# Finer-grained hand-over of the layer-2 batch norm between ScalarE, TensorE and VectorE, with an earlier first scatter hand-off in the edge phase

A Trainium2 kernel in raw Bass, reviewed for correctness before it was run.

## The reference

~~~python
import numpy as np
import jax
import jax.numpy as jnp
def _softmax(x, axis=-1):
    return jax.nn.softmax(x, axis=axis)
def _gelu(x):
    return jax.nn.gelu(x, approximate=True)
def _silu(x):
    return jax.nn.silu(x)
def _sigmoid(x):
    return jax.nn.sigmoid(x)
def _layernorm(x, axis=-1, eps=1e-05):
    m = jnp.mean(x, axis=axis, keepdims=True)
    v = jnp.var(x, axis=axis, keepdims=True)
    return (x - m) / jnp.sqrt(v + eps)
def _scatter_add(tgt, idx, src, axis=0):
    return tgt.at[idx].add(src)
def _segment_sum(src, seg, n):
    return jax.ops.segment_sum(src, seg, n)
kernel_name = 'mk_gnn_resnorm_d4_gnn_r16_a76f2f'
def setup_inputs(seed: int=0):
    np.random.seed(seed)
    _w = jnp.asarray
    def _rec_inputs():
        import jax
        import jax.numpy as jnp
        _gk = jax.random.key(seed)
        x = -0.0002117 + 1 * jax.random.normal(jax.random.fold_in(_gk, 1), (6250, 256), jnp.float32)
        src = jax.random.randint(jax.random.fold_in(_gk, 2), (100000,), 0, 6250, jnp.int32)
        dst = jnp.minimum((6250 * jax.random.uniform(jax.random.fold_in(_gk, 3), (100000,)) ** 2.0).astype(jnp.int32), 99999)
        _o = jnp.argsort(dst, stable=True)
        src = src[_o]
        dst = dst[_o]
        edge_attr_128 = -0.000128692 + 0.999872 * jax.random.normal(jax.random.fold_in(_gk, 12), (100000, 128), jnp.float32)
        edge_weight = jax.random.uniform(jax.random.fold_in(_gk, 14), (100000,), jnp.float32, 0.0, 1)
        return (x, src, dst, edge_attr_128, edge_weight)
    x, src, dst, edge_attr_128, edge_weight = _rec_inputs()
    def _L0_gnn_setup():
        import jax, jax.numpy as jnp
        import numpy as np
        N_NODES = 6250
        N_EDGES = 100000
        D_IN = 256
        D_OUT = 256
        key = jax.random.key(seed)
        k1, k2, k3, k4 = jax.random.split(key, 4)
        x = jax.random.normal(k1, (N_NODES, D_IN), dtype=jnp.float32)
        edge_index = jax.random.randint(k2, (2, N_EDGES), 0, N_NODES, dtype=jnp.int64)
        W = jax.random.normal(k3, (D_OUT, D_IN), dtype=jnp.float32) * (1.0 / np.sqrt(D_IN))
        b = jax.random.normal(k4, (D_OUT,), dtype=jnp.float32) * 0.01
        return {'x': x, 'edge_index': edge_index, 'W': W, 'b': b}
    _L0_gnn_all = _L0_gnn_setup()
    _L0_gnn_in = {k: v for k, v in _L0_gnn_all.items() if k in ('W', 'b')}
    del _L0_gnn_all
    def _L1_gnn_setup():
        import jax, jax.numpy as jnp
        import numpy as np
        N_NODES = 6250
        N_EDGES = 18750
        DIM = 256
        LN_EPS = 1e-05
        key = jax.random.key(seed)
        ks = jax.random.split(key, 4)
        scale = 1.0 / np.sqrt(DIM)
        h = jax.random.normal(ks[0], (N_NODES, DIM), dtype=jnp.float32)
        edge_index = jax.random.randint(ks[1], (2, N_EDGES), 0, N_NODES, dtype=jnp.int64)
        W1 = jax.random.normal(ks[2], (DIM, DIM), dtype=jnp.float32) * scale
        b1 = jnp.zeros((DIM,), dtype=jnp.float32)
        W2 = jax.random.normal(ks[3], (DIM, DIM), dtype=jnp.float32) * scale
        b2 = jnp.zeros((DIM,), dtype=jnp.float32)
        eps = jnp.zeros((), dtype=jnp.float32)
        gamma = jnp.ones((DIM,), dtype=jnp.float32)
        beta = jnp.zeros((DIM,), dtype=jnp.float32)
        return {'h': h, 'edge_index': edge_index, 'W1': W1, 'b1': b1, 'W2': W2, 'b2': b2, 'eps': eps, 'gamma': gamma, 'beta': beta}
    _L1_gnn_all = _L1_gnn_setup()
    _L1_gnn_in = {k: v for k, v in _L1_gnn_all.items() if k in ('W1', 'b1', 'W2', 'b2', 'eps', 'gamma', 'beta')}
    del _L1_gnn_all
    def _L2_gnn_setup():
        import jax, jax.numpy as jnp
        import numpy as np
        N = 6250
        E = 200000
        DI = 256
        DO = 256
        BN_EPS = 1e-05
        def _bn_relu(h, gamma, beta):
            mean = jnp.mean(h, axis=0)
            var = jnp.var(h, axis=0)
            hn = (h - mean) * jax.lax.rsqrt(var + BN_EPS)
            return jax.nn.relu(hn * gamma + beta)
        key = jax.random.key(seed)
        ks = jax.random.split(key, 6)
        x = jax.random.normal(ks[0], (N, DI), dtype=jnp.float32)
        edge_row = jax.random.randint(ks[1], (E,), 0, N, dtype=jnp.int32)
        edge_col = jax.random.randint(ks[2], (E,), 0, N, dtype=jnp.int32)
        edge_vals = jnp.ones((E,), dtype=jnp.float32)
        eps = jnp.zeros((1,), dtype=jnp.float32)
        W1 = jax.random.normal(ks[3], (DI, DO), dtype=jnp.float32) * 0.05
        b1 = jnp.zeros((DO,), dtype=jnp.float32)
        g1 = jnp.ones((DO,), dtype=jnp.float32)
        be1 = jnp.zeros((DO,), dtype=jnp.float32)
        W2 = jax.random.normal(ks[4], (DO, DO), dtype=jnp.float32) * 0.05
        b2 = jnp.zeros((DO,), dtype=jnp.float32)
        g2 = jnp.ones((DO,), dtype=jnp.float32)
        be2 = jnp.zeros((DO,), dtype=jnp.float32)
        return {'x': x, 'edge_row': edge_row, 'edge_col': edge_col, 'edge_vals': edge_vals, 'eps': eps, 'W1': W1, 'b1': b1, 'g1': g1, 'be1': be1, 'W2': W2, 'b2': b2, 'g2': g2, 'be2': be2}
    _L2_gnn_all = _L2_gnn_setup()
    _L2_gnn_in = {k: v for k, v in _L2_gnn_all.items() if k in ('eps', 'W1', 'b1', 'g1', 'be1', 'W2', 'b2', 'g2', 'be2')}
    del _L2_gnn_all
    def _L3_gnn_setup():
        import jax, jax.numpy as jnp
        import numpy as np
        SLOPE = 0.2
        N_NODES = 625
        N_EDGES = 20000
        D_NODE = 256
        D_EDGE = 128
        D_HID = 256
        key = jax.random.key(seed)
        ks = jax.random.split(key, 10)
        node_features = jax.random.normal(ks[0], (N_NODES, D_NODE), dtype=jnp.float32)
        edge_features = jax.random.normal(ks[1], (N_EDGES, D_EDGE), dtype=jnp.float32)
        edge_index = jax.random.randint(ks[2], (2, N_EDGES), 0, N_NODES, dtype=jnp.int64)
        def lin(k, fan_in, fan_out):
            lim = 1.0 / np.sqrt(fan_in)
            kw, kb = jax.random.split(k)
            W = jax.random.uniform(kw, (fan_in, fan_out), minval=-lim, maxval=lim, dtype=jnp.float32)
            b = jax.random.uniform(kb, (fan_out,), minval=-lim, maxval=lim, dtype=jnp.float32)
            return (W, b)
        w_W, w_b = lin(ks[3], D_NODE, D_HID)
        ew_W, ew_b = lin(ks[4], D_EDGE, D_HID)
        a_W, a_b = lin(ks[5], 3 * D_HID, 1)
        return {'node_features': node_features, 'edge_features': edge_features, 'edge_index': edge_index, 'w_W': w_W, 'w_b': w_b, 'ew_W': ew_W, 'ew_b': ew_b, 'a_W': a_W, 'a_b': a_b}
    _L3_gnn_all = _L3_gnn_setup()
    _L3_gnn_in = {k: v for k, v in _L3_gnn_all.items() if k in ('w_W', 'w_b', 'ew_W', 'ew_b', 'a_W', 'a_b')}
    del _L3_gnn_all
    return {'x': x, 'src': src, 'dst': dst, 'edge_attr_128': edge_attr_128, 'edge_weight': edge_weight, 'L0_gnn_W': _L0_gnn_in['W'], 'L0_gnn_b': _L0_gnn_in['b'], 'L1_gnn_W1': _L1_gnn_in['W1'], 'L1_gnn_b1': _L1_gnn_in['b1'], 'L1_gnn_W2': _L1_gnn_in['W2'], 'L1_gnn_b2': _L1_gnn_in['b2'], 'L1_gnn_eps': _L1_gnn_in['eps'], 'L1_gnn_gamma': _L1_gnn_in['gamma'], 'L1_gnn_beta': _L1_gnn_in['beta'], 'L2_gnn_eps': _L2_gnn_in['eps'], 'L2_gnn_W1': _L2_gnn_in['W1'], 'L2_gnn_b1': _L2_gnn_in['b1'], 'L2_gnn_g1': _L2_gnn_in['g1'], 'L2_gnn_be1': _L2_gnn_in['be1'], 'L2_gnn_W2': _L2_gnn_in['W2'], 'L2_gnn_b2': _L2_gnn_in['b2'], 'L2_gnn_g2': _L2_gnn_in['g2'], 'L2_gnn_be2': _L2_gnn_in['be2'], 'L3_gnn_w_W': _L3_gnn_in['w_W'], 'L3_gnn_w_b': _L3_gnn_in['w_b'], 'L3_gnn_ew_W': _L3_gnn_in['ew_W'], 'L3_gnn_ew_b': _L3_gnn_in['ew_b'], 'L3_gnn_a_W': _L3_gnn_in['a_W'], 'L3_gnn_a_b': _L3_gnn_in['a_b']}
def reference(x, src, dst, edge_attr_128, edge_weight, L0_gnn_W, L0_gnn_b, L1_gnn_W1, L1_gnn_b1, L1_gnn_W2, L1_gnn_b2, L1_gnn_eps, L1_gnn_gamma, L1_gnn_beta, L2_gnn_eps, L2_gnn_W1, L2_gnn_b1, L2_gnn_g1, L2_gnn_be1, L2_gnn_W2, L2_gnn_b2, L2_gnn_g2, L2_gnn_be2, L3_gnn_w_W, L3_gnn_w_b, L3_gnn_ew_W, L3_gnn_ew_b, L3_gnn_a_W, L3_gnn_a_b):
    import jax
    import jax.numpy as jnp
    def _L0_gnn_ref(x, edge_index, W, b):
        import jax, jax.numpy as jnp
        import numpy as np
        N_NODES = 6250
        N_EDGES = 100000
        D_IN = 256
        D_OUT = 256
        h = jnp.einsum('nd,od->no', x, W) + b
        row, col = (edge_index[0], edge_index[1])
        msgs = h[col]
        out = jax.ops.segment_sum(msgs, row, num_segments=h.shape[0])
        return out
    def _L1_gnn_ref(h, edge_index, W1, b1, W2, b2, eps, gamma, beta):
        import jax, jax.numpy as jnp
        import numpy as np
        N_NODES = 6250
        N_EDGES = 18750
        DIM = 256
        LN_EPS = 1e-05
        src, dst = (edge_index[0], edge_index[1])
        agg = jax.ops.segment_sum(h[src], dst, num_segments=h.shape[0])
        z = (1.0 + eps) * h + agg
        z = jax.nn.relu(z @ W1 + b1) @ W2 + b2
        r = z + h
        mu = jnp.mean(r, axis=-1, keepdims=True)
        var = jnp.mean(jnp.square(r - mu), axis=-1, keepdims=True)
        ln = (r - mu) * jax.lax.rsqrt(var + LN_EPS) * gamma + beta
        return jax.nn.relu(ln)
    def _L2_gnn_ref(x, edge_row, edge_col, edge_vals, eps, W1, b1, g1, be1, W2, b2, g2, be2):
        import jax, jax.numpy as jnp
        import numpy as np
        N = 6250
        E = 200000
        DI = 256
        DO = 256
        BN_EPS = 1e-05
        def _bn_relu(h, gamma, beta):
            mean = jnp.mean(h, axis=0)
            var = jnp.var(h, axis=0)
            hn = (h - mean) * jax.lax.rsqrt(var + BN_EPS)
            return jax.nn.relu(hn * gamma + beta)
        n = x.shape[0]
        msgs = edge_vals[:, None] * x[edge_col]
        agg = jax.ops.segment_sum(msgs, edge_row, num_segments=n)
        h = (1.0 + eps[0]) * x + agg
        h = _bn_relu(h @ W1 + b1, g1, be1)
        h = _bn_relu(h @ W2 + b2, g2, be2)
        return h
    def _L3_gnn_ref(node_features, edge_features, edge_index, w_W, w_b, ew_W, ew_b, a_W, a_b):
        import jax, jax.numpy as jnp
        import numpy as np
        SLOPE = 0.2
        N_NODES = 625
        N_EDGES = 20000
        D_NODE = 256
        D_EDGE = 128
        D_HID = 256
        N = node_features.shape[0]
        lrelu = lambda x: jax.nn.leaky_relu(x, negative_slope=SLOPE)
        h = lrelu(node_features @ w_W + w_b)
        edge_h = lrelu(edge_features @ ew_W + ew_b)
        tgt = edge_index[0]
        nbr = edge_index[1]
        h_i = h[tgt]
        h_j = h[nbr]
        e_ij = jnp.concatenate([h_i, h_j, edge_h], axis=-1) @ a_W + a_b
        seg_max = jax.ops.segment_max(e_ij, tgt, num_segments=N)
        ex = jnp.exp(e_ij - seg_max[tgt])
        seg_sum = jax.ops.segment_sum(ex, tgt, num_segments=N)
        alpha = ex / seg_sum[tgt]
        msg = alpha * h_j
        out = jax.ops.segment_sum(msg, tgt, num_segments=N)
        return lrelu(out)
    edge_index = jnp.stack([src, dst])
    x = _layernorm(x + _L0_gnn_ref(x, edge_index, L0_gnn_W, L0_gnn_b), axis=-1)
    x = _layernorm(x + _L1_gnn_ref(x, edge_index, L1_gnn_W1, L1_gnn_b1, L1_gnn_W2, L1_gnn_b2, L1_gnn_eps, L1_gnn_gamma, L1_gnn_beta), axis=-1)
    x = _layernorm(x + _L2_gnn_ref(x, src, dst, edge_weight, L2_gnn_eps, L2_gnn_W1, L2_gnn_b1, L2_gnn_g1, L2_gnn_be1, L2_gnn_W2, L2_gnn_b2, L2_gnn_g2, L2_gnn_be2), axis=-1)
    x = _layernorm(x + _L3_gnn_ref(x, edge_attr_128, edge_index, L3_gnn_w_W, L3_gnn_w_b, L3_gnn_ew_W, L3_gnn_ew_b, L3_gnn_a_W, L3_gnn_a_b), axis=-1)
    return x
_drawn_inputs = setup_inputs
def setup_inputs(seed=0):
    import zlib
    import numpy as np
    out = dict(_drawn_inputs(seed))
    spreads = {'L1_gnn_b1': (0.0, 0.8),
     'L1_gnn_b2': (0.0, 0.55),
     'L1_gnn_gamma': (1.0, 0.2),
     'L1_gnn_beta': (0.0, 0.1),
     'L2_gnn_b1': (0.0, 2.0),
     'L2_gnn_g1': (1.0, 0.2),
     'L2_gnn_be1': (0.0, 0.1),
     'L2_gnn_b2': (0.0, 2.0),
     'L2_gnn_g2': (1.0, 0.2),
     'L2_gnn_be2': (0.0, 0.1)}
    factors = {'edge_attr_128': 4.94, 'L3_gnn_ew_W': 5.354, 'L3_gnn_ew_b': 32.076, 'L3_gnn_a_W': 3.822}
    for name, (base, spread) in spreads.items():
        noise = np.random.default_rng([zlib.crc32(name.encode()), seed]).standard_normal(out[name].shape)
        drawn = base * np.exp(spread * noise) if base else spread * noise
        out[name] = jnp.asarray(drawn.astype(out[name].dtype))
    for name, factor in factors.items():
        out[name] = (out[name] * factor).astype(out[name].dtype)
    return out
~~~

## The kernel before

This version passed the check below.

Parts that the change does not touch are left out, as marked.

~~~python
from contextlib import ExitStack
import concourse.bass as bass
from concourse import mybir
P = 128
ALU = mybir.AluOpType
ACT = mybir.ActivationFunctionType
F32 = mybir.dt.float32
I32 = mybir.dt.int32
BF16 = mybir.dt.bfloat16
U8 = mybir.dt.uint8
AX_X = mybir.AxisListType.X
N_NODES = 6250
N_EDGES = 100000
D = 256
D_EDGE = 128
KC = D // P
T = -(-N_NODES // P)
LAST = N_NODES - (T - 1) * P
NPAD = T * P
COLS = 800
EP = N_EDGES // COLS
SLOPE = 0.2
LN_EPS = 1e-5
BN_EPS = 1e-5
G = 8
RG = 4
R = G * RG
MOST_SLOTS = (N_EDGES + T * (P - 1)) // P
ITERS = -(-MOST_SLOTS // R)
SLOTS = ITERS * R
GROUPS = SLOTS // G
RECORDS = P * SLOTS
UC = -(-SLOTS // P)
assert N_EDGES // P + 1 + T - 1 <= SLOTS
SC = 8
SG = 4
SITERS = COLS // (SC * SG)
EC = 4
ES = SC * SG // EC
AR = 4
OUT_OF_RANGE = 1 << 20
NOWHERE = 127 + P * 50000
NO_NODE = 8191
BIG = 1e30
FLOOR = -1e20
HW = D + 1
SB = 4
NB = -(-T // SB)
assert EP * COLS == N_EDGES and SB * (NB - 1) + 1 == T and NB % 2 and SITERS * SC * SG == COLS
def wait(eng, sem, n):
    if not isinstance(n, int) or n > 0:
        eng.wait_ge(sem, n)
def rounds(eng, n, body, first=True):
    if first:
        body(0)
    with eng.Fori(1 if first else 0, n) as i:
        body(i)
def batches(eng, body):
    body(0, 0, SB)
    body(1, 1, SB)
# ... lines 61 to 63 left out
    body(NB - 1, 0, 1)
def staggered(eng, ahead, behind):
    def body(b, q, nt):
        ahead(b, q, nt)
# ... lines 68 to 70 left out
    behind(NB - 1, 0, 1)
def each_batch(body):
    for b in range(NB):
        body(b, b % 2, min(SB, T - b * SB))
def gnn_program(nc, a, out):
    with ExitStack() as ctx:
        def sb(name, shape, dt=F32):
            return ctx.enter_context(nc.sbuf_tensor(name, shape, dt))
        table = [nc.dram_tensor(f"table{i}", [NPAD, HW if i == 3 else D], F32).ap() for i in range(4)]
        rec_src = nc.dram_tensor("rec_src", [RECORDS, 4], F32).ap()
        rec_dst = nc.dram_tensor("rec_dst", [RECORDS, 2], F32).ap()
        row_src = nc.dram_tensor("row_src", [P * COLS // P, P], I32).ap()
        row_dst = nc.dram_tensor("row_dst", [P * COLS // P, P], I32).ap()
        X = sb("X", [P, T, D])
        ACC = sb("ACC", [P, T * D])
        ZT = sb("ZT", [P, T * HW])
# ... lines 87 to 92 left out
        W = sb("W", [P, 2 * KC, D])
# ... lines 94 to 183 left out
        ps = ctx.enter_context(nc.psum_tensor("ps", [P, 8, 512], F32))
# ... lines 185 to 199 left out
        sem = {n: ctx.enter_context(nc.semaphore(n)) for n in names.split()}
        gathered = [ctx.enter_context(nc.semaphore(f"gathered{i}")) for i in range(RG)]
        scattered = [ctx.enter_context(nc.semaphore(f"scattered{i}")) for i in range(SG)]
        ln_var = [ctx.enter_context(nc.semaphore(f"ln_var{i}")) for i in range(5)]
        ln_ready = [ctx.enter_context(nc.semaphore(f"ln_ready{i}")) for i in range(5)]
        ln_sqrt = [ctx.enter_context(nc.semaphore(f"ln_sqrt{i}")) for i in range(5)]
        scattered2 = [ctx.enter_context(nc.semaphore(f"scattered2_{i}")) for i in range(SG)]
        attr_in = [ctx.enter_context(nc.semaphore(f"attr_in{i}")) for i in range(AR)]
        TABLE_IN = [16 * NB * (i + 1) for i in range(4)]
        WEIGHTS = [80, 160, 192, 256]
        ZB = {1: 0, 2: NB, "2b": 2 * NB}
        YB = {0: 0, 1: NB, 3: 2 * NB}
        ESTEPS = COLS // EC
        KEYS_IN = 7 * 16
        LN_PLACE = {0: 0, 2: 1, 3: 2, 4: 3}
        FILL_IN = 4 * 16
        def tiles(view, b, nt):
            return view[:, b * SB:b * SB + nt] if isinstance(b, int) else view[:, bass.ds(b * SB, nt)]
        def nodes(b, n):
            return slice(b * SB * P, b * SB * P + n) if isinstance(b, int) else bass.ds(b * (SB * P), n)
        def nodes_of(b, nt):
# ... lines 221 to 226 left out
        def _(sp):
# ... lines 228 to 261 left out
            def load_attr(i):
                for u in range(ES):
                    n = i * ES + u
                    wait(sp, sem["pay_ready"], n - (AR - 1))
                    c = bass.ds(n * EC, EC)
                    sp.dma_start(attr[0:120, u % AR, :, :], rows[0:120, c, :]).then_inc(attr_in[u % AR], 16)
                    sp.dma_start(attr[120:EP, u % AR, :, :], rows[120:EP, c, :]).then_inc(attr_in[u % AR], 16)
            rounds(sp, SITERS, load_attr)
            for k in range(SG):
                sp.wait_ge(scattered[k], 16 * SC * SITERS)
            sp.dma_start(meta_src[:, :, :], rec_src.rearrange("(l s) f -> l s f", l=P)).then_inc(sem["records_in"], 16)
            with sp.If(read_order(sp) > 0):
# ... lines 274 to 311 left out
        def _(pool):
# ... lines 313 to 315 left out
            pool.iota(iota[:, :], [[1, P]], base=0, channel_multiplier=0,
                      allow_small_or_imprecise_dtypes=True).then_inc(sem["consts"], 1)
            pool.iota(slot_no[:, :], [[1, SLOTS]], base=0, channel_multiplier=0,
                      allow_small_or_imprecise_dtypes=True).then_inc(sem["consts"], 1)
            pool.iota(lane_no[:, :], [[0, 1]], base=0, channel_multiplier=1,
                      allow_small_or_imprecise_dtypes=True).then_inc(sem["consts"], 1)
            pool.wait_ge(sem["consts"], 5)
            pool.affine_select(out=ident[:, :], in_=ident[:, :], compare_op=ALU.not_equal, fill=1.0, base=0,
# ... lines 324 to 329 left out
            def hold(held, before_this, ready, n):
                pool.wait_ge(sem[held], before_this)
                pool.wait_ge(ready, n)
                pool.tensor_tensor(token[0:1, :], token[0:1, :], token[0:1, :], ALU.add).then_inc(sem[held], 1)
            def scatter(dram, fields, held, ready, scattered):
                with pool.Fori(0, SITERS) as i:
                    for k in range(SG):
                        g = i * SG + k
                        hold(held, g + 1, sem[ready], g * 2 + 2)
                        for c in range(SC):
                            pool.indirect_dma_start(
                                dram, bass.IndirectOffsetOnAxis(ap=sidx[:, k, c:c + 1], axis=0),
                                spay[:, k, c, 0:fields], None,
                                bounds_check=record_bound, oob_is_err=False).then_inc(scattered[k], 16)
            def gather(layer):
                width = HW if layer == 3 else D
# ... lines 346 to 348 left out
                with pool.Fori(0, ITERS) as i:
                    for k in range(RG):
                        g = i * RG + (layer * GROUPS + k)
                        hold("idx_token", g + (SITERS * SG + 1), sem["idx_ready"], g + 1)
                        for j in range(G):
                            pool.indirect_dma_start(
                                ring[:, k * G + j, 0:width], None, table[layer],
                                bass.IndirectOffsetOnAxis(ap=gidx[:, k, j:j + 1], axis=0),
                                bounds_check=node_bound, oob_is_err=False).then_inc(gathered[k], 16)
            pool.wait_ge(sem["fill_in"], FILL_IN)
            scatter(rec_src, 4, "idx_token", "scat_ready", scattered)
            pool.wait_ge(sem["units_known"], 1)
            for rows, into in zip((row_src, row_dst), unit_row):
                for c in range(UC):
                    n = min(P, SLOTS - c * P)
                    pool.indirect_dma_start(into[0:n, c, :], None, rows,
                                            bass.IndirectOffsetOnAxis(ap=unit_at[0:n, c:c + 1], axis=0),
                                            bounds_check=row_bound, oob_is_err=False).then_inc(sem["units_in"], 16)
            with pool.If(read_order(pool) > 0):
                pool.wait_ge(sem["idx_token"], SITERS * SG + 1)
# ... lines 369 to 374 left out
        def _(act):
# ... lines 376 to 385 left out
            def rows0(b, q, nt):
                copy_xT(0, "y_psum", YB[0])(b, q, nt)
                wait(act, sem["y_psum"], b + 1)
                wait(act, sem["table_in"], b * 16)
                nc.scalar.copy(z1[:, 0:nt * D], psf[:, 512 * 4:512 * 4 + nt * D]).then_inc(sem["y_used"], 1)
            batches(act, rows0)
            act.wait_ge(sem["cols_in"], 16 * 12)
            act.wait_ge(sem["table_in"], TABLE_IN[0])
            act.wait_ge(sem["ew_psum"], 1)
            nc.scalar.copy(ewT, ps[:, 6, 0:D]).then_inc(sem["lin_ready"], 1)
            nc.scalar.activation(lin[:, 0:KC], col[:, A3:A3 + KC], ACT.Copy, scale=SLOPE).then_inc(sem["lin_ready"], 1)
            nc.scalar.activation(a_relu, a_relu, ACT.Copy, scale=1.0 - SLOPE).then_inc(sem["w_ready"], 1)
            act.wait_ge(sem["ew_psum"], 2)
            nc.scalar.copy(w_line, ps[:, 6, D:D + P]).then_inc(sem["w_ready"], 1)
            nc.scalar.copy(lin[:, KC:KC + 1], ps[:, 6, D + P:D + P + 1]).then_inc(sem["w_ready"], 1)
            def copy_attrT(n, u):
                wait(act, sem["attrT_psum"], n + 1)
                wait(act, sem["ez_psum"], n - 3)
                nc.scalar.copy(attrT[:, u % 4, :], ps[:, u % 2, :]).then_inc(sem["attrT_sbuf"], 1)
            def hand_scatter(n, i, fields, ready, scattered):
                for k in range(SG):
                    wait(act, scattered[k], i * (16 * SC))
                    c = bass.ds(i * (SG * SC) + k * SC, SC)
                    nc.scalar.copy(sidx[:, k, :], rec_of[n][:, c]).then_inc(sem[ready], 1)
                    nc.scalar.copy(spay[:, k, :, 0:fields], pay[n][:, c, :]).then_inc(sem[ready], 1)
            def edge_round(i, first=False, last=False):
                for u in range(ES):
                    if not (last and u == ES - 1):
                        copy_attrT(i * ES + u + 1, u + 1)
                if not first:
                    wait(act, sem["record_ready"], 1)
                    wait(act, sem["pay_ready"], i * ES)
                    hand_scatter(0, i - 1, 4, "scat_ready", scattered)
            copy_attrT(0, 0)
            edge_round(0, first=True)
            edge_round(1)
            with act.Fori(2, SITERS - 1) as i:
                edge_round(i)
            edge_round(SITERS - 1, last=True)
            act.wait_ge(sem["pay_ready"], ESTEPS)
            hand_scatter(0, SITERS - 1, 4, "scat_ready", scattered)
            with act.If(read_order(act) > 0):
                act.wait_ge(sem["record_ready"], 2)
                for k in range(SG):
                    act.wait_ge(scattered[k], 16 * SC * SITERS)
                rounds(act, SITERS, lambda i: hand_scatter(1, i, 2, "scat2_ready", scattered2))
                act.wait_ge(sem["records_dst"], 16)
            def hand_gather(layer, i):
                for k in range(RG):
                    wait(act, sem["summed"], i * R + (layer * SLOTS + (k - RG + 1) * G))
                    src = meta[layer][:, bass.ds(i * R + k * G, G), 0].bitcast(I32)
                    nc.scalar.copy(gidx[:, k, :], src).then_inc(sem["idx_ready"], 1)
            def root(n):
                def body(b, q, nt):
                    wait(act, ln_var[n], b + 1)
                    nc.scalar.activation(norms(n)[:, q, 0:nt, 9], norms(n)[:, q, 0:nt, 8], ACT.Sqrt).then_inc(ln_sqrt[n], 1)
                return body
            def normalize(n):
                def body(b, q, nt):
                    wait(act, ln_ready[n], b + 1)
                    act.sem_inc(sem["act_may"], 1)
                    for j in range(nt):
                        t = b * SB + j
                        one = slice(t, t + 1) if isinstance(t, int) else bass.ds(t, 1)
                        ins = nc.scalar.activation(X[:, one, :].rearrange("p o d -> p (o d)"),
                                                   acc3[:, one, :].rearrange("p o d -> p (o d)"), ACT.Identity,
                                                   scale=norms(n)[:, q, j, 10:11], bias=norms(n)[:, q, j, 11:12])
                    ins.then_inc(sem["rows_done"], 1)
                return body
            def init_acc(layer):
                def body(b, q, nt):
                    wait(act, sem["rows_done"], b + ((layer - 1) * NB + 1))
                    act.sem_inc(sem["act_may"], 1)
                    eps = col[:, EPS1 + layer - 1:EPS1 + layer]
                    nc.scalar.activation(tiles(accd, b, nt), tiles(X[:, :, :], b, nt), ACT.Copy,
# ... lines 461 to 472 left out
            def mlp1(b, q, nt):
                wait(act, sem["z_psum"], b + 1)
                wait(act, sem["y_psum"], b + YB[1])
                for m in range(KC):
                    nc.scalar.activation(z1[:, m * 512:m * 512 + nt * P], ps[:, 4 + m, 0:nt * P], ACT.Relu,
                                         bias=col[:, B1 + m:B1 + m + 1]).then_inc(sem["z_sbuf"], 1)
                if not isinstance(b, int) or b > 0:
                    root(1)(b - 1, 1 - q, SB)
                if not isinstance(b, int) or b + 1 < NB:
                    copy_xT(1, "z_psum", ZB[1])(b + 1, 1 - q, SB)
                if not isinstance(b, int) or b > 0:
                    root(2)(b - 1, 1 - q, SB)
                if not isinstance(b, int) or b > 1:
                    normalize(2)(b - 2, q, SB)
                    init_acc(2)(b - 2, q, SB)
            batches(act, mlp1)
            root(1)(NB - 1, 0, 1)
            root(2)(NB - 1, 0, 1)
            for b, nt in ((NB - 2, SB), (NB - 1, 1)):
                normalize(2)(b, b % 2, nt)
                init_acc(2)(b, b % 2, nt)
            def weigh(g, c0, q):
# ... lines 495 to 499 left out
                act.wait_ge(sem["weighed"], g * G + G)
                act.sem_inc(sem["scaled"], 1)
                act.sem_inc(sem["sel_ready"], 1)
            def weighted_round(i, last=False):
                for k in range(RG):
                    weigh(i * RG + k, i * R + k * G, k % 2)
                    if not last and k > 0:
                        hand_next(2, i, k - 1)
                if not last:
                    hand_next(2, i, RG - 1)
            def hand_next(layer, i, k):
                wait(act, sem["summed"], i * R + (layer * SLOTS + (k + 1) * G))
                src = meta[layer][:, bass.ds(i * R + (R + k * G), G), 0].bitcast(I32)
                nc.scalar.copy(gidx[:, k, :], src).then_inc(sem["idx_ready"], 1)
            hand_gather(2, 0)
            weighted_round(0)
            with act.Fori(1, ITERS - 1) as i:
                weighted_round(i)
            weighted_round(ITERS - 1, last=True)
            def lin2(which):
                def body(b, q, nt):
                    if which == 0 and (not isinstance(b, int) or b + 1 < NB):
                        copy_xT(2, "z_psum", ZB[2])(b + 1, 1 - q, SB)
                    wait(act, sem["z_psum"], b + (ZB[2] + which * NB + 1))
                    bcol = (L2B1, L2B2)[which]
                    for m in range(KC):
                        nc.scalar.activation(ztf[:, m, nodes(b, nt * P)], ps[:, 4 + m, 0:nt * P], ACT.Identity,
                                             bias=col[:, bcol + m:bcol + m + 1]).then_inc(sem["z_sbuf"], 1)
                return body
            def norm2(which):
                act.wait_ge(sem["bn_var"], which + 1)
                nc.scalar.activation(mv[:, :, 3], mv[:, :, 2], ACT.Sqrt).then_inc(sem["bn_sqrt"], 1)
                act.wait_ge(sem["bn_scale"], which + 1)
                for m in range(KC):
                    nc.scalar.activation(ztf[:, m, :], ztf[:, m, :], ACT.Relu, bias=mv[:, m, 6:7],
                                         scale=mv[:, m, 5:6]).then_inc(sem["bn_applied"], 1)
            copy_xT(2, "z_psum", ZB[2])(0, 0, SB)
            for which in range(2):
                batches(act, lin2(which))
                norm2(which)
            staggered(act, root(3), normalize(3))
            batches(act, copy_xT(3, "y_psum", YB[3]))
            def mask_logits(g):
                wait(act, sem["ne_ready"], g + 1)
                wait(act, sem["ev_ready"], g + 1)
                wait(act, sem["t_psum"], g)
                for j in range(G):
                    nc.scalar.activation(logit[:, j, :], other[:, j, :], ACT.Identity, scale=-BIG,
                                         bias=ev[:, j:j + 1]).then_inc(sem["mask_part"], 1)
                act.wait_ge(sem["mask_part"], g * G + G)
                act.sem_inc(sem["mask_logit"], 1)
            def exponentials(g, q):
                wait(act, sem["bias_ready"], g + 1)
                wait(act, sem["run_done"], g - 1)
                wait(act, sem["added"], g * G + (3 * SLOTS - G))
                nc.scalar.activation(corr[:, q, :], att[:, 4, :], ACT.Exp).then_inc(sem["corr_ready"], 1)
                wait(act, sem["p_psum"], g)
                for j in range(G):
                    nc.scalar.activation(probT[:, j, :], att_bank(q)[:, j * P:(j + 1) * P], ACT.Exp,
                                         bias=bias[:, q, j:j + 1], accum_out=rsum[:, q, j:j + 1]).then_inc(sem["probT_ready"], 1)
            def copy_probs(g, q):
                wait(act, sem["p_psum"], g + 1)
                wait(act, sem["summed"], g * G + (3 * SLOTS - G))
                nc.scalar.copy(sel[:, q, :, :].rearrange("p s e -> p (s e)"), att_bank(q)).then_inc(sem["sel_ready"], 1)
            def attend_round(i, last=False):
                for k in range(RG):
                    g = i * RG + k
                    if not last or k + 1 < RG:
                        exponentials(g + 1, (k + 1) % 2)
                    if not last:
                        hand_next(3, i, k)
                    if not last or k + 1 < RG:
                        copy_probs(g + 1, (k + 1) % 2)
                    if not last or k + 3 < RG:
                        mask_logits(g + 3)
            hand_gather(3, 0)
# ... lines 576 to 603 left out
        def _(pe):
            def counts(n):
# ... lines 606 to 608 left out
                if n == 1:
                    nc.tensor.matmul(ps[:, 7, 120:121], ones[:, :], unordered[:, 1:2], start=True, stop=True)
                nc.tensor.matmul(ps[:, 7, 0:T], before[:, :], small[:, min(n, 1), :], start=True, stop=True).then_inc(sem["prefix"], 1)
            def end_columns(n):
                pe.wait_ge(sem["ends_ready"], n + 1)
# ... lines 614 to 617 left out
            def slot_tiles(n):
                pe.wait_ge(sem["past_ready"], n + 1)
                h = SLOTS // 2
                nc.tensor.matmul(ps[:, 7, 0:h], ones[0:T, :], past[0:T, 0:h], start=True, stop=True).then_inc(sem["tile_psum"], 1)
                pe.wait_ge(sem["tile_ready"], 2 * n + 1)
                nc.tensor.matmul(ps[:, 7, 0:h], ones[0:T, :], past[0:T, h:], start=True, stop=True).then_inc(sem["tile_psum"], 1)
            def turn(phase, view):
                def body(b, q, nt):
# ... lines 626 to 633 left out
            def rows_out(b, nt, lhs, w0, b0, used0, bias_row=None):
# ... lines 635 to 642 left out
                mm.then_inc(sem["y_psum"], 1)
            def columns_out(b, nt, rhs, w0, batch0):
                wait(pe, sem["z_sbuf"], b * 2 + 2 * batch0)
                for m in range(KC):
# ... lines 647 to 681 left out
            def turn_attr(i, u):
                q, n = u % 2, i * ES + u
                wait(pe, attr_in[u % AR], i * (32 * ES // AR) + 32 * (u // AR + 1))
                wait(pe, sem["attrT_sbuf"], n - 1)
                for j in range(EC):
                    mm = nc.tensor.transpose(ps[:, q, j * P:(j + 1) * P], attr[:, u % AR, j, :], ident[:, :])
                mm.then_inc(sem["attrT_psum"], 1)
            def edge_z(i, u):
                q, n = u % 2, i * ES + u
                wait(pe, sem["attrT_sbuf"], n + 1)
                wait(pe, sem["pay_ready"], n - 1)
                for j in range(EC):
                    o = ps[:, 2 + 2 * q + j // 2, (j % 2) * D:(j % 2 + 1) * D]
                    nc.tensor.matmul(o, ones16, z_bias[:, 0:D], start=True, stop=False)
                    mm = nc.tensor.matmul(o, attrT[:, u % 4, j * P:(j + 1) * P], ewW[:, :], start=False, stop=True)
                mm.then_inc(sem["ez_psum"], 1)
            def edge_round(i, last=False):
                for u in range(ES):
                    if not (last and u == ES - 1):
# ... lines 701 to 737 left out
            def slot_sums(layer, g, i, k):
                wait(pe, gathered[k], i * (16 * G) + (layer * ITERS + 1) * 16 * G)
                wait(pe, sem["sel_ready"], g + (layer * GROUPS + 1))
                for j in range(G):
# ... lines 742 to 744 left out
                    nc.tensor.matmul(slot_sum(j), sel[:, k % 2, j, :], ring[:, k * G + j, 0:D],
                                     start=True, stop=True).then_inc(sem["summed"], 1)
            rounds(pe, ITERS, lambda i: aggregate(0, i))
            rounds(pe, ITERS, lambda i: aggregate(1, i), first=False)
            pe.wait_ge(sem["added"], 2 * SLOTS)
            pe.wait_ge(sem["weights_in"], WEIGHTS[1])
            turn(1, accd)(0, 0, SB)
            def mlp1(b, q, nt):
                wait(pe, sem["xT_sbuf"], b * 2 + (2 * NB + 2))
                columns_out(b, nt, lambda k: xT[:, q, k, 0:nt * P], 0, ZB[1])
                if b + 1 < NB:
                    turn(1, accd)(b + 1, 1 - q, min(SB, T - (b + 1) * SB))
                wait(pe, sem["z_sbuf"], b * 2 + 2)
                rows_out(b, nt, lambda k, j: z1[:, k * 512 + j * P:k * 512 + (j + 1) * P], KC, 6, YB[1])
            each_batch(mlp1)
            rounds(pe, ITERS, lambda i: aggregate(2, i), first=False)
            pe.wait_ge(sem["added"], 3 * SLOTS)
            pe.wait_ge(sem["weights_in"], WEIGHTS[2])
            turn(2, accd)(0, 0, SB)
            def lin2a(b, q, nt):
                if b + 1 < NB:
                    turn(2, accd)(b + 1, 1 - q, min(SB, T - (b + 1) * SB))
                wait(pe, sem["xT_sbuf"], b * 2 + (4 * NB + 2))
                columns_out(b, nt, lambda k: xT[:, q, k, 0:nt * P], 0, ZB[2])
            each_batch(lin2a)
            pe.wait_ge(sem["bn_applied"], KC)
            each_batch(lambda b, q, nt: columns_out(b, nt, lambda k: ztf[:, k, nodes(b, nt * P)], KC, ZB["2b"]))
            pe.wait_ge(sem["bn_applied"], 2 * KC)
            def turn_back(b, q, nt):
                wait(pe, sem["back_used"], b - 1)
                for j in range(nt):
                    for k in range(KC):
                        c = (j % 2) * D + k * P
                        src = ztf[:, k, nodes(b, nt * P)][:, j * P:(j + 1) * P]
                        mm = nc.tensor.transpose(ps[:, 2 * q + j // 2, c:c + P], src, ident[:, :])
                mm.then_inc(sem["back_psum"], 1)
            each_batch(turn_back)
            pe.wait_ge(sem["back_used"], NB)
            pe.wait_ge(sem["weights_in"], WEIGHTS[3])
            def node_rows(b, q, nt):
                wait(pe, sem["rows_done"], b + (2 * NB + 1))
                turn(3, X)(b, q, nt)
                wait(pe, sem["xT_sbuf"], b * 2 + (6 * NB + 2))
                rows_out(b, nt, lambda k, j: xT[:, q, k, j * P:(j + 1) * P], 0, 4, YB[3])
            each_batch(node_rows)
            pe.wait_ge(sem["s1_ready"], 1)
            nc.tensor.transpose(ps[0:T, 6, 0:P], s1[:, :], ident[:, :]).then_inc(sem["c_psum"], 1)
            pe.wait_ge(sem["c_ready"], 1)
            h = SLOTS // 2
            for j in range(2):
                nc.tensor.matmul(ps[:, 4 + j, 0:h], before[0:T, :], reset[0:T, j * h:(j + 1) * h], start=True,
                                 stop=True).then_inc(sem["c_psum"], 1)
            pe.wait_ge(sem["c_ready"], 4)
            def turn_logits(g, q):
# ... lines 799 to 812 left out
            turn_logits(2, 0)
            def attend_round(i, last=False):
                for k in range(RG):
                    g = i * RG + k
# ... lines 817 to 826 left out
        def _(dve):
# ... lines 828 to 849 left out
            link(v.tensor_copy(pay_dst[:, :, 0].bitcast(I32), key[0]))
            def tile_counts(n, which):
                link(v.tensor_scalar(ibuf, key[which], 7, None, ALU.arith_shift_right))
                link(v.tensor_copy(bucket, ibuf))
# ... lines 854 to 859 left out
                with dve.Fori(0, T) as b:
                    v.tensor_scalar(mask[:, bass.ds(b, 1), :].rearrange("p o c -> p (o c)"), bucket,
                                    iota[:, bass.ds(b, 1)], None, ALU.is_equal, ALU.add,
                                    accum_out=small[:, which, bass.ds(b, 1)]).then_inc(sem["counted"], 1)
                dve.wait_ge(sem["prefix"], n + 1)
                link(v.tensor_copy(small[:, 5, :], ps[:, 7, 0:T]))
# ... lines 866 to 874 left out
            def tile_ends(n):
                link(v.tensor_tensor_scan(ends[:, n, 0, :], ones[:, 0:T], small[:, 4, :], 0.0, ALU.mult, ALU.add))
                v.tensor_tensor(ends[:, n, 1, :], ends[:, n, 0, :], small[:, 4, :], ALU.subtract).then_inc(sem["ends_ready"], 1)
                dve.wait_ge(sem["ends_ready"], n + 1)
            def rank_edges(n, which):
                link(v.tensor_scalar(rec_of[which], key[which], P - 1, None, ALU.bitwise_and))
                link(v.tensor_copy(pay[which][:, :, 1], rec_of[which]))
# ... lines 882 to 886 left out
                for b in range(T):
                    wait(dve, sem["ranked"], which * T + b - 1)
                    v.tensor_tensor_scan(run[b % 2], ones[:, 0:1].to_broadcast([P, COLS]), mask[:, b, :],
                                         small[:, 5, b:b + 1], ALU.mult, ALU.add).then_inc(sem["scanned"], 1)
                    dve.wait_ge(sem["scanned"], which * T + b + 1)
                    wait(dve, sem["ranked"], which * T + b)
                    v.copy_predicated(pos, mask[:, b, :], run[b % 2]).then_inc(sem["ranked"], 1)
                dve.wait_ge(sem["ranked"], (which + 1) * T)
                lane, slot = run[0].bitcast(I32), run[1].bitcast(I32)
                link(v.tensor_copy(ibuf, pos))
                link(v.tensor_scalar(lane, ibuf, P - 1, None, ALU.bitwise_and))
                link(v.tensor_scalar(slot, ibuf, 7, None, ALU.arith_shift_right))
                v.scalar_tensor_tensor(rec_of[which], lane, float(SLOTS), slot, ALU.mult, ALU.add).then_inc(sem["record_ready"], 1)
                dve.wait_ge(sem["record_ready"], which + 1)
            def tiles_of_slots(n, into):
                dve.wait_ge(sem["endT_psum"], n + 1)
# ... lines 903 to 932 left out
            def edge_sums(i, u):
# ... lines 934 to 944 left out
                v.scalar_tensor_tensor(pay_src[:, bass.ds(n * EC, EC), 3], zsum[:, q, 0, :], lin[:, KC:KC + 1],
                                       zsum[:, q, 1, :], ALU.add, ALU.add).then_inc(sem["pay_ready"], 1)
            def edge_round(i):
                for u in range(ES):
                    edge_sums(i, u)
            edge_round(0)
            tiles_of_slots(0, tile_src)
            with dve.Fori(1, SITERS) as i:
                edge_round(i)
            dve.wait_ge(sem["pay_ready"], ESTEPS)
            tile_counts(1, 1)
            link(v.tensor_tensor_scan(ends[:, 1, 0, :], ones[:, 0:T], small[:, 2, :], 0.0, ALU.mult, ALU.add))
# ... lines 957 to 1001 left out
            for k in range(SG):
                dve.wait_ge(scattered[k], 16 * SC * SITERS)
            v.memset(ZT[:, :], 0.0).then_inc(sem["acc_zero"], 1)
            dve.wait_ge(sem["acc_zero"], 1)
# ... lines 1006 to 1021 left out
            def accumulate(layer, i, k):
                into = tile_sums(slot_tile[layer], i, k)
                for j in range(G):
# ... lines 1025 to 1029 left out
                    v.tensor_tensor(dst, slot_sum(j), dst, ALU.add).then_inc(sem["added"], 1)
            def aggregate(layer, i, last=False):
                for k in range(RG):
                    if not (last and k == RG - 1):
# ... lines 1034 to 1084 left out
            stats_step0, recip_step0 = norm_steps("ln_step0", 2), norm_steps("ln_step1", 1)
            staggered(dve, stats0, rows_0)
            dve.wait_ge(sem["acc_init"], NB)
            aggregate_all(1)
# ... lines 1089 to 1092 left out
            def mlp1(b, q, nt):
# ... lines 1094 to 1098 left out
                row_stats(1, stepA, accd, b, q, nt)
                if not isinstance(b, int) or b > 0:
                    last1(b - 1, 1 - q, SB)
                one_over(1, stepB, b, q, nt)
                for j in range(nt):
                    ins = v.scalar_tensor_tensor(tile_of(accd, b, j), tile_of(accd, b, j), norms(1)[:, q, j, 6:7],
                                                 bc[:, 1, :], ALU.subtract, ALU.mult)
                stepB(b, ins)
                for j in range(nt):
                    ins = v.scalar_tensor_tensor(tile_of(accd, b, j), tile_of(accd, b, j), norms(1)[:, q, j, 10:11],
                                                 bc[:, 2, :], ALU.mult, ALU.add)
                stepB(b, ins)
                stepB(b, v.scalar_tensor_tensor(rows, rows, 0.0, tiles(X[:, :, :], b, nt), ALU.max, ALU.add))
                row_stats(2, stepB, accd, b, q, nt)
            def last1(b, q, nt):
                one_over(2, stepC, b, q, nt)
            batches(dve, mlp1)
            last1(NB - 1, 0, 1)
            dve.wait_ge(sem["acc_init"], 2 * NB)
            aggregate_all(2)
            for which, (g, be) in enumerate(((G1, BE1), (G2, BE2))):
                def gather_stats(b, q, nt):
                    wait(dve, sem["z_sbuf"], b * 2 + 2 * (ZB[2] + which * NB + 1))
                    n = nt * P if not isinstance(b, int) else min(nt * P, N_NODES - b * SB * P)
                    for m in range(KC):
                        v.bn_stats(stats[:, m, bass.ds(b, 1), :].rearrange("p o s -> p (o s)"),
                                   ztf[:, m, nodes(b, n)]).then_inc(sem["bn_in"], 1)
                if which:
                    dve.wait_ge(sem["bn_applied"], KC)
                batches(dve, gather_stats)
                dve.wait_ge(sem["bn_in"], (which + 1) * NB * KC)
                for m in range(KC):
                    link(v.bn_aggr(mv[:, m, 0:2], stats[:, m, :, :].rearrange("p b s -> p (b s)")))
                v.tensor_scalar(mv[:, :, 2], mv[:, :, 1], BN_EPS, None, ALU.add).then_inc(sem["bn_var"], 1)
                dve.wait_ge(sem["bn_sqrt"], which + 1)
                link(v.reciprocal(mv[:, :, 4], mv[:, :, 3]))
                link(v.tensor_tensor(mv[:, :, 5], mv[:, :, 4], col[:, g:g + 2], ALU.mult))
                link(v.tensor_tensor(mv[:, :, 7], mv[:, :, 0], mv[:, :, 5], ALU.mult))
                v.tensor_tensor(mv[:, :, 6], col[:, be:be + 2], mv[:, :, 7], ALU.subtract).then_inc(sem["bn_scale"], 1)
                dve.wait_ge(sem["bn_scale"], which + 1)
            back_step, back_last = norm_steps("ln_step2", 2), norm_steps("ln_step3", 1)
            def back(b, q, nt):
                wait(dve, sem["back_psum"], b + 1)
                rows_from(2 * q, b, nt, tiles(accd, b, nt), tiles(X[:, :, :], b, nt), "back_used")
                wait(dve, sem["back_used"], b + 1)
                row_stats(3, back_step, accd, b, q, nt)
            def rows_2(b, q, nt):
                one_over(3, back_last, b, q, nt)
            staggered(dve, back, rows_2)
            dve.wait_ge(sem["weights_in"], WEIGHTS[3])
            h_step = norm_steps("h_step", 2)
            def node_rows(b, q, nt):
                wait(dve, sem["y_psum"], b + (YB[3] + 1))
# ... lines 1152 to 1155 left out
                for j in range(nt):
                    t = b * SB + j
                    one = slice(t, t + 1) if isinstance(t, int) else bass.ds(t, 1)
                    row = tile_of(ht[:, :, 0:D], b, j)
                    v.scalar_tensor_tensor(tile_of(accd, b, j), row, 1.0, bc[:, 1, :], ALU.mult, ALU.mult,
# ... lines 1161 to 1164 left out
                v.tensor_copy(tiles(ht, b, nt)[:, :, D], s2[:, nodes_of(b, nt)]).then_inc(sem["ht_ready"], 1)
            batches(dve, node_rows)
            dve.wait_ge(sem["h_step"], 2 * NB)
            v.tensor_scalar(s1[:, :], s1[:, :], col[:, AB:AB + 1], None, ALU.add).then_inc(sem["s1_ready"], 1)
# ... lines 1169 to 1195 left out
            MAX_STEPS = 4
# ... lines 1197 to 1219 left out
            def after(i, k, n):
                return (i, k + n) if k + n < RG else (i + 1, k + n - RG)
            def attend(i, k, last):
                g, q = i * RG + k, k % 2
                into = tile_sums(tile_src, i, k)
# ... lines 1225 to 1230 left out
                for j in range(G):
# ... lines 1232 to 1240 left out
                    if j == 3 and (not last or k + 3 < RG):
                        edge_values(*after(i, k, 3))
            def attend_round(i, last=False):
                for k in range(RG):
                    attend(i, k, last)
# ... lines 1246 to 1280 left out
INPUTS = ["x", "src", "dst", "edge_attr_128", "edge_weight", "L0_gnn_W", "L0_gnn_b", "L1_gnn_W1", "L1_gnn_b1",
# ... lines 1282 to 1284 left out
def kernel(**inputs):
# ... lines 1286 to 1291 left out
    for name in INPUTS:
# ... lines 1293 to 1296 left out
        args[name] = nc.dram_tensor(f"in_{name}", v.shape, mybir.dt.from_np(v.dtype), kind="ExternalInput").ap()
    out = nc.dram_tensor("out", (N_NODES, D), mybir.dt.float32, kind="ExternalOutput").ap()
# ... lines 1299 to 1301 left out
~~~

## The change

The two batch-norm ReLU passes of layer 2 are cut from one whole-tensor activation per feature half into one per node batch. The second linear layer and the transposes back to rows can then start on a batch as soon as it is normalized. On ScalarE the first pass is staggered with the second linear layer's evacuation, and the second pass with the roots and normalizations of layer norm 3. `bn_applied` becomes a per-batch count. In the edge phase, the first block of records is handed to the scatter after two attribute copies of round 1 rather than eight.

~~~diff
--- before.py
+++ after.py
@@ -407,19 +407,19 @@
                     wait(act, scattered[k], i * (16 * SC))
                     c = bass.ds(i * (SG * SC) + k * SC, SC)
                     nc.scalar.copy(sidx[:, k, :], rec_of[n][:, c]).then_inc(sem[ready], 1)
                     nc.scalar.copy(spay[:, k, :, 0:fields], pay[n][:, c, :]).then_inc(sem[ready], 1)
-            def edge_round(i, first=False, last=False):
+            def edge_round(i, first=False, early=False, last=False):
                 for u in range(ES):
                     if not (last and u == ES - 1):
                         copy_attrT(i * ES + u + 1, u + 1)
-                if not first:
-                    wait(act, sem["record_ready"], 1)
-                    wait(act, sem["pay_ready"], i * ES)
-                    hand_scatter(0, i - 1, 4, "scat_ready", scattered)
+                    if u == (1 if early else ES - 1) and not first:
+                        wait(act, sem["record_ready"], 1)
+                        wait(act, sem["pay_ready"], i * ES)
+                        hand_scatter(0, i - 1, 4, "scat_ready", scattered)
             copy_attrT(0, 0)
             edge_round(0, first=True)
-            edge_round(1)
+            edge_round(1, early=True)
             with act.Fori(2, SITERS - 1) as i:
                 edge_round(i)
             edge_round(SITERS - 1, last=True)
             act.wait_ge(sem["pay_ready"], ESTEPS)
@@ -520,25 +520,38 @@
                 def body(b, q, nt):
                     if which == 0 and (not isinstance(b, int) or b + 1 < NB):
                         copy_xT(2, "z_psum", ZB[2])(b + 1, 1 - q, SB)
                     wait(act, sem["z_psum"], b + (ZB[2] + which * NB + 1))
+                    act.sem_inc(sem["act_may"], 1)
                     bcol = (L2B1, L2B2)[which]
                     for m in range(KC):
                         nc.scalar.activation(ztf[:, m, nodes(b, nt * P)], ps[:, 4 + m, 0:nt * P], ACT.Identity,
                                              bias=col[:, bcol + m:bcol + m + 1]).then_inc(sem["z_sbuf"], 1)
                 return body
-            def norm2(which):
+            def bn_root(which):
                 act.wait_ge(sem["bn_var"], which + 1)
                 nc.scalar.activation(mv[:, :, 3], mv[:, :, 2], ACT.Sqrt).then_inc(sem["bn_sqrt"], 1)
                 act.wait_ge(sem["bn_scale"], which + 1)
+            def bn_relu(b, q, nt):
                 for m in range(KC):
-                    nc.scalar.activation(ztf[:, m, :], ztf[:, m, :], ACT.Relu, bias=mv[:, m, 6:7],
+                    part = ztf[:, m, nodes(b, nt * P)]
+                    nc.scalar.activation(part, part, ACT.Relu, bias=mv[:, m, 6:7],
                                          scale=mv[:, m, 5:6]).then_inc(sem["bn_applied"], 1)
             copy_xT(2, "z_psum", ZB[2])(0, 0, SB)
-            for which in range(2):
-                batches(act, lin2(which))
-                norm2(which)
-            staggered(act, root(3), normalize(3))
+            batches(act, lin2(0))
+            bn_root(0)
+            staggered(act, bn_relu, lin2(1))
+            bn_root(1)
+            def bn_relu_and_norm(b, q, nt):
+                bn_relu(b, q, nt)
+                if not isinstance(b, int) or b > 0:
+                    root(3)(b - 1, 1 - q, SB)
+                if not isinstance(b, int) or b > 1:
+                    normalize(3)(b - 2, q, SB)
+            batches(act, bn_relu_and_norm)
+            root(3)(NB - 1, 0, 1)
+            normalize(3)(NB - 2, 1, SB)
+            normalize(3)(NB - 1, 0, 1)
             batches(act, copy_xT(3, "y_psum", YB[3]))
             def mask_logits(g):
                 wait(act, sem["ne_ready"], g + 1)
                 wait(act, sem["ev_ready"], g + 1)
@@ -766,12 +779,14 @@
                     turn(2, accd)(b + 1, 1 - q, min(SB, T - (b + 1) * SB))
                 wait(pe, sem["xT_sbuf"], b * 2 + (4 * NB + 2))
                 columns_out(b, nt, lambda k: xT[:, q, k, 0:nt * P], 0, ZB[2])
             each_batch(lin2a)
-            pe.wait_ge(sem["bn_applied"], KC)
-            each_batch(lambda b, q, nt: columns_out(b, nt, lambda k: ztf[:, k, nodes(b, nt * P)], KC, ZB["2b"]))
-            pe.wait_ge(sem["bn_applied"], 2 * KC)
+            def lin2b(b, q, nt):
+                pe.wait_ge(sem["bn_applied"], (b + 1) * KC)
+                columns_out(b, nt, lambda k: ztf[:, k, nodes(b, nt * P)], KC, ZB["2b"])
+            each_batch(lin2b)
             def turn_back(b, q, nt):
+                pe.wait_ge(sem["bn_applied"], (NB + b + 1) * KC)
                 wait(pe, sem["back_used"], b - 1)
                 for j in range(nt):
                     for k in range(KC):
                         c = (j % 2) * D + k * P
@@ -1122,10 +1137,8 @@
                     n = nt * P if not isinstance(b, int) else min(nt * P, N_NODES - b * SB * P)
                     for m in range(KC):
                         v.bn_stats(stats[:, m, bass.ds(b, 1), :].rearrange("p o s -> p (o s)"),
                                    ztf[:, m, nodes(b, n)]).then_inc(sem["bn_in"], 1)
-                if which:
-                    dve.wait_ge(sem["bn_applied"], KC)
                 batches(dve, gather_stats)
                 dve.wait_ge(sem["bn_in"], (which + 1) * NB * KC)
                 for m in range(KC):
                     link(v.bn_aggr(mv[:, m, 0:2], stats[:, m, :, :].rearrange("p b s -> p (b s)")))
~~~

## The check

The check is the build for the chip, then a run in the instruction-level simulator with its race detector on. The run must end, and the outputs must be finite and agree with the reference within bounds. The ways it can end:

A. it passes
B. a data race: two accesses to the same memory (SBUF, PSUM or DRAM) that nothing orders, a PSUM bank conflict among them
C. a semaphore race: a wait that different increments can meet, or an increment or clear that is not ordered with a wait and can change what the wait sees
D. deadlock or hang: instructions wait on each other for ever, whether the build finds the cycle, the simulator stops, or the run times out
E. NaN or inf turns up in an output or on the way
F. wrong values: finite, but they differ from the reference by more than the check allows
G. a read of memory that was never written or still holds another tile's data, or an access out of bounds
H. the build refuses the kernel: no space, an operand or instruction that the hardware rules do not allow, or a check of the builder such as low-precision accumulation
I. the chip stops the program with an error

## The review, before the run

Sizes: T = 49, NB = 13 (twelve batches of four tiles and one of one), KC = 2, SITERS = 25, ES = 8.

**`bn_applied` counts.** ScalarE adds KC per batch, so 26 per pass. TensorE waits `(b + 1) * KC` (2..26) in `lin2b` and `(NB + b + 1) * KC` (28..52) in `turn_back`. Each value is met exactly when that batch's second half is written. VectorE's old wait on KC is removed. No other visible line waits on this semaphore. A stale `2 * KC` wait in SP's omitted weight loads would now pass after two batches.

**`ztf`, first pass.**
- `bn_relu(b)` overwrites `ztf[b]` only after `bn_root(0)`. `bn_var` there follows every `bn_stats` read, and each of those followed `z_sbuf`.
- `lin2(1)(b)` overwrites `ztf[b]` after `z_psum >= b + 27`, which TensorE raises after its reads of that batch.
- `bn_relu(b + 1)` runs beside TensorE's reads of batch b, on disjoint columns.
- Batches cover 12*512 + 128 = 6272 columns, the padded node count.

**VectorE without its wait.** `gather_stats` for `which = 1` waits `z_sbuf >= 2b + 54`. There are 52 increments before `lin2(1)`, so this means batch b is evacuated, which comes after its ReLU in ScalarE's order. The new `mv[:, :, 5]` and `mv[:, :, 6]` are written after all 13 batches, hence after `z_sbuf` 78. That increment follows the last `bn_relu(12)` read of `mv`. The Trainium skill's PSUM page calls the ScalarE queue strict FIFO, and the old code already relied on in-order completion: `normalize` increments `rows_done` on its last activation only.

**`ztf`, second pass.** `bn_root(1)` waits `bn_var` 2, after all statistics reads. `turn_back(b)` then reads batch b after its own count.

**Deadlock, first pass.** ScalarE runs bn_relu(0), bn_relu(1), lin2(0), bn_relu(2), lin2(1) and so on. `lin2(1)(b)` needs TensorE batch b, which needs ReLU b (already issued) and `z_sbuf >= 2b + 52` (earlier batches). This closes.

**Deadlock, second pass.** ScalarE body b is ReLU b, root b-1, normalize b-2.
- Root b-1 needs VectorE `back(b-1)`, then `turn_back(b-1)`, then ReLU b-1, which is already done.
- Normalize b-2 needs `rows_2(b-2)`, which VectorE runs after `back(b-1)` and which needs root b-2, issued in the previous body.
- The tail is root 12, normalize 11 with q = 1, normalize 12 with q = 0; parities and sizes are right.

**`norms(3)` double buffer.** The old order put root b after normalize b-2 and before normalize b-1. The new order keeps that, so `one_over(b)`, which needs root b's result, still cannot overwrite columns 10 and 11 under normalize b-2.

**PSUM.** `turn_back` uses banks 0–1 or 2–3 by parity, guarded by `back_used >= b - 1`. `lin2` keeps banks 4 and 5 under `z_sbuf`. ScalarE touches no PSUM while transposing back overlaps the ReLU.

**`act_may`.** The extra increment in `lin2` matches the pattern in `normalize` and `init_acc`. No visible instruction waits on it.

**Early scatter hand-off.** In round 1 ScalarE copies n = 9 and 10, then waits `record_ready` 1 and `pay_ready` 8.
- `pay_ready` 8 comes from VectorE's `edge_round(0)`, which needs copies 0..7 only.
- `hand_scatter(0, 0)` waits for nothing else, since its `scattered` threshold is 0.
- Copy 10 needs transpose 10, preceded by `edge_z(8)`, which needs `pay_ready` 7. No cycle.
- The hand-off is no longer implicitly after `tiles_of_slots(0)`. It reads `rec_of[0]` and `pay` columns 0–31, all finished before `pay_ready` 8, and writes `sidx` and `spay` for the first time. Pool still waits `fill_in` and `scat_ready`; the total count is unchanged.

**Build and numerics.** Dynamic `ztf[:, m, nodes(...)]` slices were already built in `lin2`. The arithmetic per element is unchanged.

Least trust: the omitted SP weight loads, which must not depend on the old `bn_applied` values. After that comes any omitted scratch sharing between `tiles_of_slots` and the scatter buffers.

A 0.87, B 0.05, C 0.02, D 0.03, E 0.003, F 0.015, G 0.004, H 0.006, I 0.002.

Forecast: A

## The result

The version passed the check.

## Which parts matter

Each of these was run through the same check:

- the change without its part at lines 415 to 421 (from `if not first:`) of the kernel before: passed the check
- the change without its part at lines 524 to 524 (from `bcol = (L2B1, L2B2)[which]`) of the kernel before: passed the check
- the change without its part at lines 770 to 1127 (from `pe.wait_ge(sem["bn_applied"], KC)`) of the kernel before: failed with a data race ("RaceCondition: Single-core race (core 0) / WRITE(ZT) without proper synchronization with prior op READ(ZT) which is PE instruction #5644, but this WRITE is only synchronized with PE instructions through #5643. / Prior Instruction I-5355 :  PE Matmult wait:S[bn_applied]>=4 out=[dt.float32@ps_set:[[4096, 128], [1, 128]]] in=[dt.float32@ident_set:[[128, 128], [1, 128]], dt.float32@ZT_set:[[12593, 128], [1, 128]]] start_tensor_calc=True stop_tensor_calc=True is_transpose=True tile_size=(128, 128) tile_position=(0, 0) ")

## Why

The riskiest part is `bn_applied`. ScalarE used to raise it KC times per pass, after whole halves of `ztf`. Now `bn_relu` raises it KC = 2 times per batch, 26 times per pass with NB = 13.

**Second pass.** `turn_back` waits `(NB + b + 1) * KC`, which is 28 + 2b. That value is reached only when the second-pass ReLU of batch b has written both halves. The transposes of batch b therefore follow its ReLU.

The run without the part at lines 770 to 1127 shows what a stale threshold does. TensorE then waits on `2 * KC`, which is 4, and the failing Matmult has `is_transpose=True` and `wait:S[bn_applied]>=4`. The new ScalarE code reaches 4 at the second batch of the first pass. TensorE leaves the second linear layer and starts transposing with nothing tying it to the second pass.

The race names a WRITE(ZT) not ordered behind that READ(ZT). The message does not name the writing engine. From the code, the second-pass `bn_relu` is the likely writer. The `bn_applied` wait stands on the first transpose, which reads batch 0. The other ScalarE writes to batch 0 shown in the code come before it: `lin2b` waits `z_sbuf` up to 76, past the evacuation of batch 0 by `lin2(1)`.

**First pass.** `lin2b` waits `(b + 1) * KC`. A second ordering exists for b > 0. `columns_out` waits `z_sbuf >= 2b + 52`, so batch b - 1 of `lin2(1)` is evacuated. ScalarE issues `bn_relu(b)` before that evacuation, as the staggered order has it. The old `KC` wait would thus have covered batch 0, and `z_sbuf` the rest. That agrees with the reported race falling on a transpose, but the left-out run restores all these waits together and does not isolate `lin2b`. `lin2b` alone with the old wait: not run.

**Overwriting `ztf`.** `lin2(1)(b)` writes batch b after `z_psum >= b + 27`, hence after TensorE read it. The second-pass ReLU follows `bn_root(1)`, whose `bn_var` follows every `bn_stats` read.

**VectorE without its wait.** For `which = 1`, `gather_stats` waits `z_sbuf >= 2b + 54`, and 52 increments precede `lin2(1)`. So it reads batch b only after its evacuation, which follows its ReLU on ScalarE. The new scales in `mv` come after all 13 batches, hence after the last first-pass read of the old ones.

**Interleaving on ScalarE.** In `bn_relu_and_norm`, body b issues ReLU b, root b - 1, normalize b - 2. Each wait points at work whose ScalarE part was issued earlier in this order. Moving root b before ReLU b would hang: root b precedes ReLU b and needs VectorE's statistics of batch b, which need `turn_back(b)`, which needs that ReLU. Not run.

**Early hand-off.** In round 1 ScalarE waits `pay_ready` 8 after copies 9 and 10. VectorE's `edge_round(0)` supplies 8 from copies 0 to 7. The `if u == ...` test stands beside the `if not (last ...)` test, so the last round still hands its block over. The change without this part passed, so it is not needed for correctness.

**`act_may`.** The change without the added increment passed as well. Neither run shows what it is for.

The reordering on ScalarE was not taken out separately in any run.

## On a chip

With VectorE's `bn_applied` wait dropped, its order against the in-place ReLU runs through TensorE: `lin2b` waits `bn_applied`, `lin2(1)(b)` waits the resulting `z_psum`, and VectorE waits the `z_sbuf` of `lin2(1)(b)`. Because `bn_relu(b + 1)` is issued before `lin2(1)(b)`, the count in `bn_applied` stands for batch b only if ScalarE activations complete in issue order. The `z_sbuf` backup for `lin2b` described above needs the same. The Trainium skill's "PSUM — Partial Sum Buffer" page calls that queue strict FIFO and says engine-attached updates fire on completion, which supports this without measuring this pattern. No chip run is shown.

## The review in hindsight

The forecast A was right. The deciding step was the count: "`(b + 1) * KC` (2..26) in `lin2b` and `(NB + b + 1) * KC` (28..52) in `turn_back`", with 26 increments per pass.

The left-out run confirms that this threshold carries weight in `turn_back`. The review's remark that a stale `2 * KC` wait "would now pass after two batches" is the mechanism behind that race, though the review raised it only for the omitted SP loads.

One real gap is small. The review lists `z_sbuf >= 2b + 52` under deadlock but does not say that it also orders `lin2b(b)` after `bn_relu(b)` for b > 0. It therefore does not separate the wait in `lin2b`, which has a backup for every batch but the first, from the wait in `turn_back`, which has no visible backup for any batch.

## What to carry to other kernels

When a semaphore changes from one increment per pass to one per batch, recompute every wait on it. An old threshold can be met in an earlier pass, as `bn_applied >= 4` was in the left-out run, and the consumer then runs ahead of the later writes. For each such wait, ask batch by batch whether another semaphore already orders the pair; the wait with no backup deserves the most careful arithmetic.
